# A change to a kernel

A Trainium2 kernel in raw Bass. Each change is traced through the code before it is run; then its result is given, and at the end why.

## The inputs

The reference program's inputs, by name, type and shape:

~~~text
L0_attn_x: float32 [4, 1024, 512]
L0_attn_conv_w: float32 [512, 1, 4]
L0_attn_conv_b: float32 [512]
L0_attn_xproj_w: float32 [160, 512]
L0_attn_dtproj_w: float32 [512, 128]
L0_attn_dtproj_b: float32 [512]
L0_attn_A_log: float32 [512, 16]
L0_attn_D_skip: float32 [512]
L0_ffn_Wg1: float32 [8, 512]
L0_ffn_Wg2: float32 [8, 8]
L0_ffn_Wup: float32 [8, 256, 512]
L0_ffn_bup: float32 [8, 256]
L0_ffn_Wdown: float32 [8, 512, 256]
L0_ffn_bdown: float32 [8, 512]
L0_c: float32 [4, 512]
L0_wmod: float32 [512, 3072]
~~~

## The kernel

This version passes the check below. Parts that the changes do not touch are left out, as marked.

~~~python
import concourse.bass as bass
from concourse import mybir
from contextlib import ExitStack
# ... lines 4 to 9 stand in the diff
    EPS = 1e-5
    ctx = ExitStack()
    with ctx:
        def sb(name, shape, dt=f32):
# ... lines 14 to 25 stand in the diff
        H2H = sb("H2H", [128, 4, FT], f32r)
        H2L = sb("H2L", [128, 4, FT], f32r)
        WUH = sb("WUH", [128, 4, 2048], f32r)
        WUL = sb("WUL", [128, 4, 2048], f32r)
        WD = sb("WD", [128, NM, D])
# ... lines 31 to 38 stand in the diff
        BUPH = sb("BUPH", [128, NM])
        AN = sb("AN", [128, 4, NS])
        CTX = sb("CTX", [128, 4, 4])
        SC = sb("SC", [128, 4, 4])
        MOD = sb("MOD", [128, 5, 4, 4])
        MT1 = sb("MT1", [128, 16])
        MT2 = sb("MT2", [128, 16])
        DGA = sb("DGA", [128, 4, 4])
        WG1 = sb("WG1", [128, 4, NE])
        WG2 = sb("WG2", [NE, NE])
        BDN = sb("BDN", [NE, D])
        ID = sb("ID", [128, 128])
        ONE = sb("ONE", [128, 1])
        MH = sb("MH", [128, 4])
        IO = sb("IO", [128, NE])
# ... lines 54 to 63 stand in the diff
        IX = sb("IX", [128, 2, NE], u32)
        IXF = sb("IXF", [128, 2, NE])
        DM = sb("DM", [128, 2])
        PE1 = sb("PE1", [128, 2])
        P1 = sb("P1", [128, 2])
        P2 = sb("P2", [128, 2])
        S1 = sb("S1", [128, 2, NE])
        S2 = sb("S2", [128, 2, NE])
        STT = sb("STT", [NE, FT])
        banks = [ctx.enter_context(nc.psum_tensor(f"pb{i}", [128, 512], f32)) for i in range(8)]
        DA, HT, RB = banks[0:3], banks[3:5], banks[5:8]
        bscr = nc.dram_tensor("bscr", [NC, NS, CT], f32).ap()
        sscr = nc.dram_tensor("sscr", [2 * NC, NE, FT], f32).ap()
        gscr = nc.dram_tensor("gscr", [4, D], f32).ap()
        sems = {e: ctx.enter_context(nc.semaphore(f"s_{e}")) for e in ("pe", "act", "dve", "pool")}
        queue = {e: [] for e in ("pe", "act", "dve", "pool", "sp")}
        count = {}
        tick = {}
        def after(e, names):
            for name in names:
                s, v = tick[name]
                queue[e].append(lambda eng, s=s, v=v: eng.wait_ge(s, v))
        def op(e, name, fn, *names):
            after(e, names)
            count[e] = count.get(e, 0) + 1
            tick[name] = (sems[e], count[e])
            queue[e].append(lambda eng: fn(eng).then_inc(sems[e], 1))
        def dma(sem, name, dst, src, *names):
            after("sp", names)
            if sem not in sems:
                sems[sem] = ctx.enter_context(nc.semaphore(f"s_{sem}"))
# ... lines 95 to 110 stand in the diff
            for k, (l, r) in enumerate(pairs):
                if k < n - 1:
                    queue["pe"].append(lambda eng, l=l, r=r, k=k: eng.matmul(bank, l, r, start=k == 0, stop=False))
                else:
                    op("pe", name, lambda eng: eng.matmul(bank, l, r, start=n == 1, stop=True))
        def tp(dst, src, name, *names):
            k = src.shape[0]
            op("pe", name, lambda eng: eng.transpose(dst, src, ID[0:k, 0:k]), *names)
        op("pool", "id0", lambda e: e.memset(ID[:], 0.0))
        op("pool", "id", lambda e: e.affine_select(out=ID[:], in_=ID[:], compare_op=ALU.not_equal, fill=1.0, base=0,
                                                   pattern=[[-1, 128]], channel_multiplier=1), "id0")
        op("pool", "one", lambda e: e.memset(ONE[:], 1.0))
        op("pool", "mh", lambda e: e.memset(MH[:], -0.5))
        op("pool", "io", lambda e: e.iota(IO[:], pattern=[[1, NE]], base=0, channel_multiplier=0,
                                          allow_small_or_imprecise_dtypes=True))
        x_v = x.rearrange("(c j p) d -> c p j d", p=128, j=4)
        dma("c", "ctx", CTX[:], ct)
# ... lines 128 to 135 stand in the diff
                dma("c3", "alog", AN[:], alog)
                dma("c4", "xp", XP[:], xpT.rearrange("(k p) e -> p k e", p=128))
                dma("c5", "dtp", DTP[:], dtT)
        dma("c6", "wg1", WG1[:], wg1T.rearrange("(k p) e -> p k e", p=128))
        dma("c7", "wg2", WG2[:], wg2T)
        dma("c8", "bup", BUP[:], bup)
        dma("c9", "bdn", BDN[:], bdn)
        op("act", "sc0", lambda e: e.activation(SC[:], CTX[:], ACT.Tanh, scale=0.5), "ctx")
        op("dve", "sc1", lambda e: e.scalar_tensor_tensor(out=SC[:], in0=SC[:], scalar=1.0, in1=CTX[:], op0=ALU.add,
                                                          op1=ALU.mult), "sc0", "ctx")
        op("dve", "sc", lambda e: e.tensor_scalar(SC[:], SC[:], 0.5, None, ALU.mult), "sc1")
        op("act", "an0", lambda e: e.activation(AN[:], AN[:], ACT.Exp), "alog")
        op("dve", "an", lambda e: e.tensor_scalar(AN[:], AN[:], -1.0, None, ALU.mult), "an0")
        op("dve", "buph", lambda e: e.tensor_scalar(BUPH[:], BUP[:], 0.5, None, ALU.mult), "bup")
        def clamp(src, dst, tmp, name, *names):
            op("dve", name + "a", lambda e: e.tensor_scalar(tmp, src, 0.0, 2.0, ALU.is_ge, ALU.mult), *names)
            op("dve", name + "b", lambda e: e.tensor_scalar(tmp, tmp, -1.0, None, ALU.add), name + "a")
            op("dve", name + "c", lambda e: e.tensor_tensor(dst, src, tmp, ALU.mult), name + "b")
            op("dve", name, lambda e: e.scalar_tensor_tensor(out=dst, in0=dst, scalar=0.25, in1=tmp, op0=ALU.max,
                                                             op1=ALU.mult), name + "c")
        for g in range(5):
            i, bank, free = take()
            for dt in range(4):
                mm(bank[:, dt * 4:dt * 4 + 4], ("modp", g, dt),
                   [(where[g][:, k, dt * 128:dt * 128 + 128], SC[:, k, :]) for k in range(4)],
                   ("wm", g), "sc", *free)
                free = ()
            dst = MOD[:, g].rearrange("p d b -> p (d b)")
            if g in (1, 4):
                op("dve", ("mod", g), lambda e, d=dst, b=bank: e.tensor_scalar(d, b[:, 0:16], 1.0, None, ALU.add),
                   ("modp", g, 3))
            elif g == 2:
                op("dve", ("mod0", g), lambda e, b=bank: e.tensor_copy(MT1[:], b[:, 0:16]), ("modp", g, 3))
                clamp(MT1[:], dst, MT2[:], "ga", ("mod0", g))
                tick[("mod", g)] = tick["ga"]
            else:
                op("dve", ("mod", g), lambda e, d=dst, b=bank: e.tensor_copy(d, b[:, 0:16]), ("modp", g, 3))
            give(i, ("mod", g) if g != 2 else ("mod0", g))
        op("dve", "dga", lambda e: e.tensor_tensor(DGA[:], MOD[:, 2], PV[:, :, 6:7].to_broadcast([128, 4, 4]),
# ... lines 175 to 181 stand in the diff
        dma("gs", "gs", gscr, GR0, "gb")
        def gbload(b):
            w = () if b < 2 else (("to", 4 * (b - 1) - 1, 1),)
            dma(f"gb{b % 2}", ("gb", b), GB[:, b % 2], gscr[b:b + 1, :].to_broadcast([128, D]), "gs", *w)
        gbload(0)
        gbload(1)
        def SA(g, dt, c):
            return MOD[:, g, dt, c // 2:c // 2 + 1]
        def PVc(dt, k):
            return PV[:, dt, k:k + 1]
        dma("wd", "wd", WD[:], wdT.rearrange("(m p) o -> p m o", p=128),
            ("modp", 0, 3), ("modp", 1, 3), ("modp", 2, 3), ("modp", 3, 3))
        def weights():
            th = []
            GV = G[:, 0:4096].rearrange("p (s n) -> p s n", s=2)
            wu_v = wupT.rearrange("(k p) n -> k p n", p=128)
# ... lines 198 to 256 stand in the diff
                       ("A", c, "xn", j), *free)
                    free = ()
            def ev(dt):
# ... lines 260 to 271 stand in the diff
            def conv(dt, k):
# ... lines 273 to 306 stand in the diff
                    CTM[:, a], bank[:, 0:128].rearrange("p (j n) -> p j n", j=4)[:, :, 16:32], ACT.Copy), ("A", c, "ct", 3),
                   *(() if c < 2 else (("acc", c - 2, NS - 1, 3),)))
# ... lines 309 to 341 stand in the diff
                    op("act", ("A", c, "ln", dt), lambda e, dt=dt: e.activation(XN[:, dt], XN[:, dt], ACT.Ln,
                                                                                bias=ONE[:, 0:1]),
                       ("A", c, "ex", dt), "one")
            th.append((4, ln))
            def fin(dt):
# ... lines 347 to 360 stand in the diff
                th.append((1, lambda dt=dt: fin2(dt)))
            return th
        htn = [0]
        htlast = [None, None]
        br_next = [0]
        def want_br(N):
            while br_next[0] <= min(N, NC * NS - 1):
                M = br_next[0]
                c, n = divmod(M, NS)
                if ("bw", c) not in tick or (M >= 2 and ("dbu", *divmod(M - 2, NS), 3) not in tick):
                    return
                w = () if M < 2 else (("dbu", *divmod(M - 2, NS), 3),)
# ... lines 373 to 385 stand in the diff
        def add_term(c, n, j, k):
            acc = ACC[:, c % 2, j]
            s = 1.0 if n < 0 else CTM[:, c % 2, j, n:n + 1]
# ... lines 389 to 441 stand in the diff
        def part_f(c, s):
            th = []
            F = ("F", c, s)
            cs = 2 * c + s
            j0 = 2 * s
# ... lines 447 to 459 stand in the diff
            def tr(dt):
                i, bank, free = take()
                box[dt] = (i, bank)
                for j in range(2):
                    tp(bank[:, j * 128:j * 128 + 128], XN2[:, j, dt * 128:dt * 128 + 128], (*F, "tr", dt, j),
                       (*F, "xn", j), *free)
                    free = ()
            def ev(dt):
                i, bank = box[dt]
                op("act", (*F, "h", dt), lambda e: e.activation(H2F[:, dt], bank[:, 0:FT], ACT.Identity,
                                                                scale=SA(4, dt, c), bias=SA(3, dt, c)),
                   (*F, "tr", dt, 1), ("mod", 4), ("mod", 3), *gfree[0])
                give(i, (*F, "h", dt))
            th.append((.3, lambda: tr(0)))
            for dt in range(4):
                if dt < 3:
                    th.append((.3, lambda dt=dt: tr(dt + 1)))
                th.append((.2, lambda dt=dt: ev(dt)))
            def split():
                pv = () if cs == 0 else (("up", cs - 1, NM - 1),)
                op("dve", (*F, "hh"), lambda e: e.tensor_copy(H2H[:], H2F), (*F, "h", 3), *pv)
                op("pool", (*F, "hl"), lambda e: e.tensor_tensor(H2L[:], H2F, H2H[:].bitcast(f32), ALU.subtract),
                   (*F, "hh"), *pv)
            def r1():
                i, bank, free = take()
                mm(bank[0:NE, 0:FT], (*F, "g1"), [(WG1[:, k], H2F[:, k]) for k in range(4)], "wg1", (*F, "h", 3),
                   *free)
                op("act", (*F, "tg"), lambda e: e.activation(TG, bank[0:NE, 0:FT], ACT.Tanh), (*F, "g1"),
                   *((("fin", cs - 1, 1),) if cs else ()))
                give(i, (*F, "tg"))
            def r2():
                i, bank, free = take()
                for j in range(2):
                    mm(bank[:, j * 8:j * 8 + 8], (*F, "g2", j), [(TG[:, j * 128:j * 128 + 128], WG2[:])], "wg2",
                       (*F, "tg"), *free)
                    free = ()
                op("dve", (*F, "lg"), lambda e: e.tensor_copy(LG[:].rearrange("p j e -> p (j e)"), bank[:, 0:16]),
                   (*F, "g2", 1))
                give(i, (*F, "lg"))
            def r3():
# ... lines 500 to 507 left out
                op("act", (*F, "e1"), lambda e: e.activation(PE1[:], DM[:], ACT.Exp), (*F, "dm"))
            def r4():
                op("dve", (*F, "p0"), lambda e: e.tensor_scalar(P1[:], PE1[:], 1.0, None, ALU.add), (*F, "e1"))
                op("dve", (*F, "p1"), lambda e: e.reciprocal(P1[:], P1[:]), (*F, "p0"))
                op("dve", (*F, "p2"), lambda e: e.tensor_tensor(P2[:], PE1[:], P1[:], ALU.mult), (*F, "p1"))
                for j in range(2):
                    op("dve", (*F, "s1", j), lambda e, j=j: e.tensor_scalar(
                        S1[:, j], IO[:], IXF[:, j, 0:1], P1[:, j:j + 1], ALU.is_equal, ALU.mult), (*F, "p1"),
                       (*F, "ixf"), "io")
                    op("dve", (*F, "s2", j), lambda e, j=j: e.tensor_scalar(
                        S2[:, j], IO[:], IXF[:, j, 1:2], P2[:, j:j + 1], ALU.is_equal, ALU.mult), (*F, "p2"))
                op("dve", (*F, "s"), lambda e: e.tensor_tensor(S1[:], S1[:], S2[:], ALU.add), (*F, "s2", 1),
                   (*F, "s1", 1))
            def r5():
                i, bank, free = take()
                for j in range(2):
                    tp(bank[0:NE, j * 128:j * 128 + 128], S1[:, j], (*F, "st", j), (*F, "s"), *free)
                    free = ()
                pv = () if cs == 0 else (("sw", cs - 1), ("down", cs - 1, 1))
                op("act", (*F, "stt"), lambda e: e.activation(STT[:], bank[0:NE, 0:FT], ACT.Copy), (*F, "st", 1),
                   *pv)
                give(i, (*F, "stt"))
                dma("sw", ("sw", cs), sscr[cs], STT[:], (*F, "stt"))
                for e in range(2):
                    srload(e)
            def srload(e):
                w = (("ys", cs, 2 * (e - 2) + 1),) if e >= 2 else (() if cs == 0 else (("ys", cs - 1, 2 * e + 13),))
                dma(f"sr{e % 2}", ("sr", cs, e), SR[:, e % 2], sscr[cs, e:e + 1, :].to_broadcast([128, FT]),
                    ("sw", cs), *w)
            th.append((.3, split))
            th.append((1.6, r1))
            th.append((.3, r2))
            th.append((.3, r3))
            th.append((.3, r4))
            th.append((.3, r5))
            def up(m):
                i, bank, free = take()
                box["u", m] = (i, bank)
                sl = slice(m * 128, m * 128 + 128)
                pairs = []
                for k in range(4):
                    pairs += [(WUH[:, k, sl], H2H[:, k]), (WUH[:, k, sl], H2L[:, k]), (WUL[:, k, sl], H2H[:, k])]
                mm(bank[:, 0:FT], ("up", cs, m), pairs, (*F, "hh"), (*F, "hl"), ("wlo", 3), *free)
            def act1(m):
# ... lines 552 to 558 stand in the diff
                    out=YS[:, m % 2], in0=bank[:, 0:FT], scalar=BUP[:, m:m + 1], in1=SR[:, (m // 2) % 2],
                    op0=ALU.add, op1=ALU.mult), ("th", cs, m), ("sr", cs, m // 2), *w)
                give(i, ("th", cs, m), ("ys", cs, m))
                if m % 2 and m // 2 + 2 < NE:
                    srload(m // 2 + 2)
            def act2(m):
                op("act", ("t1", cs, m), lambda e: e.activation(TH[:, m % 2], TH[:, m % 2], ACT.Copy, scale=0.5,
                                                                bias=0.5), ("th", cs, m))
                op("pool", ("g", cs, m), lambda e: e.tensor_tensor(GG[:, m], TH[:, m % 2], YS[:, m % 2], ALU.mult),
                   ("t1", cs, m), ("ys", cs, m), (*F, "g1"), (*F, "hl"), (*F, "tr", 3, 1))
            for m in range(NM + 2):
                def step(m=m):
                    if m == 0 and c % 2 == 0 and s == 0 and 0 < c // 2 < 3:
                        gbload(c // 2 + 1)
                    if m < NM:
                        up(m)
                    if 1 <= m <= NM:
                        act1(m - 1)
                    if m >= 2:
                        act2(m - 2)
                th.append((1.3, step))
            def down(j, h):
                if h == 0:
                    i, bank, free = take()
                    box["d", j] = (i, bank)
                    after("pe", ("bdn", (*F, "stt"), *free))
                    queue["pe"].append(lambda eng: eng.matmul(bank[:], STT[:, j * 128:j * 128 + 128], BDN[:],
                                                              start=True, stop=False))
                i, bank = box["d", j]
                after("pe", (("g", cs, 4 * h + 3), "wd"))
                for m in range(4 * h, 4 * h + 4):
                    l, r = GG[:, m, j * 128:j * 128 + 128], WD[:, m]
                    if m < NM - 1:
                        queue["pe"].append(lambda eng, l=l, r=r: eng.matmul(bank[:], l, r, start=False, stop=False))
                    else:
                        op("pe", ("down", cs, j), lambda eng, l=l, r=r: eng.matmul(bank[:], l, r, start=False,
                                                                                   stop=True))
            def post(j):
                i, bank = box["d", j]
                w = (("g", cs, NM - 1),) if j == 0 else (("fin", cs, 0),)
                op("dve", ("to", cs, j), lambda e: e.tensor_tensor(TO, bank[:], GB[:, (c // 2) % 2], ALU.mult),
                   ("down", cs, j), ("gb", c // 2), *w)
                give(i, ("to", cs, j))
                acc = ACC[:, c % 2, j0 + j]
                op("pool", ("fin", cs, j), lambda e: e.tensor_tensor(acc, acc, TO, ALU.add), ("to", cs, j))
                r0 = c * CT + (j0 + j) * 128
                dma(f"o{j0 + j}", ("out", c, j0 + j), out[r0:r0 + 128, :], acc, ("fin", cs, j))
            for j in range(2):
                for h in range(4):
                    th.append((3.4, lambda j=j, h=h: down(j, h)))
                    if j == 1 and h == 1:
                        th.append((.1, lambda: post(0)))
            def last():
                post(1)
                gfree[0] = (("down", cs, 1),)
            th.append((.1, last))
# ... lines 615 to 631 stand in the diff
            for c in (NC - 1,):
                after("sp", (("out", c, j),))
        after("sp", (("bw", NC - 1), ("sw", 2 * NC - 1)))
        block = ctx.enter_context(nc.Block())
        @block.sync
        def _(eng):
            for f in queue["sp"]:
                f(eng)
        @block.gpsimd
        def _(eng):
            for f in queue["pool"]:
                f(eng)
        @block.scalar
        def _(eng):
            for f in queue["act"]:
                f(eng)
        @block.vector
        def _(eng):
            for f in queue["dve"]:
                f(eng)
        @block.tensor
        def _(eng):
            for f in queue["pe"]:
                f(eng)
def kernel(L0_attn_x, L0_attn_conv_w, L0_attn_conv_b, L0_attn_xproj_w, L0_attn_dtproj_w, L0_attn_dtproj_b,
           L0_attn_A_log, L0_attn_D_skip, L0_ffn_Wg1, L0_ffn_Wg2, L0_ffn_Wup, L0_ffn_bup, L0_ffn_Wdown,
           L0_ffn_bdown, L0_c, L0_wmod):
    import numpy as np
    import concourse.bacc as bacc
    from concourse.bass_utils import run_bass_kernel_spmd
    def col(a):
        return np.asarray(a).reshape(4, 128, -1).transpose(1, 0, 2)
    pvec = np.concatenate([col(np.asarray(L0_attn_conv_w).reshape(512, 4)), col(L0_attn_conv_b),
                           col(L0_attn_dtproj_b), col(L0_attn_D_skip)], axis=2)
    ins = {
        "x": np.asarray(L0_attn_x).reshape(T, D),
        "pvec": pvec,
        "alog": col(L0_attn_A_log),
        "ct": col(np.asarray(L0_c).T),
# ... lines 671 to 686 left out
    args.append(nc.dram_tensor("out_0", (T, D), mybir.dt.float32, kind="ExternalOutput").ap())
# ... lines 688 to 690 left out
~~~

## The check

Each version is built for the chip and then run in the instruction-level simulator with its race detector on. The run must end, and the outputs must be finite and agree with the reference within bounds. A version can fail by a data race, a semaphore race, a deadlock, NaN or inf, wrong values, a read of memory that it has not written, or a refusal by the build. The simulator fills memory that was never written with NaN and refuses most reads of bytes that still belong to an earlier tile. The race detector takes semaphore waits and drains, with what follows from them, as order. Queue order serves between TensorE's matmuls and transposes, except in the row-tile case below; on another engine it does not order a compute instruction's write after an earlier compute instruction's read, whatever the distance. It also counts as data races, when nothing orders them, two engines on one PSUM bank and 32-partition quadrant, reads included; two matmuls from different row tiles of one tiling mode into one bank and quadrant; and two Pool instructions in which different Q7 cores both read or both write the same 16 partitions, the cores being counted from each operand's start partition. A wait on an engine's compute instruction covers its earlier compute instructions. Most reads of SBUF or PSUM bytes last written under another tensor's name are refused, padding included.

## Change 1, to the kernel above

~~~diff
--- before.py
+++ after.py
@@ -4,6 +4,7 @@
 T, D, NS, NC = 4096, 512, 16, 8
 CT, FT = 512, 256
 NE, NM = 8, 16
+AHEAD, F_END, A_END = 2, 0.97, 0.9
 def adaln_kernel(nc, x, pvec, alog, ct, wmod, xpT, dtT, wg1T, wg2T, wupT, bup, wdT, bdn, out):
     f32, f32r, u32 = mybir.dt.float32, mybir.dt.float32r, mybir.dt.uint32
     ALU, ACT = mybir.AluOpType, mybir.ActivationFunctionType
@@ -14,12 +15,13 @@
             return ctx.enter_context(nc.sbuf_tensor(name, shape, dt))
         ACC = sb("ACC", [128, 2, 4, D])
         U = sb("U", [128, 4, CT])
-        DEL = sb("DEL", [128, 2, 4, CT])
+        DELP = sb("DELP", [128, 2, 4, CT + 3])
+        DEL = DELP[:, :, :, 3:CT + 3]
         DU = sb("DU", [128, 2, 4, CT])
         BR = sb("BR", [128, 2, CT])
         DB = sb("DB", [128, 3, CT])
         H = sb("H", [128, 2, 4, CT])
-        G = sb("G", [128, 4112])
+        G = sb("G", [128, 4096])
         TH = sb("TH", [128, 2, FT])
         YS = sb("YS", [128, 2, FT])
         SR = sb("SR", [128, 2, FT])
@@ -31,8 +33,6 @@
         GB = sb("GB", [128, 2, D])
         XP = sb("XP", [128, 4, 160])
         DTP = sb("DTP", [128, D])
-        DTT = TH[:].rearrange("p s t -> p (s t)")
-        BCT = DTT
         TO = YS[:].rearrange("p s t -> p (s t)")
         PV = sb("PV", [128, 4, 7])
         BUP = sb("BUP", [128, NM])
@@ -54,10 +54,8 @@
         CTM = sb("CTM", [128, 2, 4, NS])
         ST = sb("ST", [128, NS, 4])
         HC = sb("HC", [128, 4, 3])
-        BS = sb("BS", [128, 4, 6])
-        MV = sb("MV", [128, 4, 2])
-        RS = sb("RS", [128, 4])
-        NMR = sb("NMR", [128, 4])
+        NA = [sb(f"NA{i}", [128, 4, k]) for i, k in enumerate((6, 2, 1, 1))]
+        NF = [sb(f"NF{i}", [128, 2, k]) for i, k in enumerate((6, 2, 1, 1))]
         TG = YS[0:NE, 0, :]
         LG = sb("LG", [128, 2, NE])
         MX = sb("MX", [128, 2, NE])
@@ -95,16 +93,18 @@
             count[sem] = count.get(sem, 0) + 16
             tick[name] = (sems[sem], count[sem])
             queue["sp"].append(lambda eng: eng.dma_start(dst, src).then_inc(sems[sem], 16))
-        ring = {"at": 0, "held": [None] * 3}
-        def take():
-            i = ring["at"] % 3
-            ring["at"] += 1
-            last = ring["held"][i]
-            ring["held"][i] = "open"
+        held = [None] * 3
+        turn = [0]
+        def take(i=None):
+            if i is None:
+                i = 1 + turn[0] % 2
+                turn[0] += 1
+            last = held[i]
+            held[i] = "open"
             assert last != "open"
             return i, RB[i], () if last is None else last
         def give(i, *names):
-            ring["held"][i] = names
+            held[i] = names
         def mm(bank, name, pairs, *names):
             after("pe", names)
             n = len(pairs)
@@ -128,8 +128,9 @@
         dma("c2", "pv", PV[:], pvec)
         wm_v = wmod.rearrange("(k p) (g n) -> g p k n", p=128, g=6)
         WDv = WD[:].rearrange("p (g k) d -> p g k d", g=4)
-        where = [WDv[:, 0], WDv[:, 1], WDv[:, 2], WDv[:, 3], DEL[:, 1], DU[:, 1]]
-        dma("x", ("x", 0), ACC[:, 0], x_v[0])
+        where = [WDv[:, 0], WDv[:, 1], WDv[:, 2], WDv[:, 3], DEL[:, 1], G[:, 0:2048].rearrange("p (k n) -> p k n", k=4)]
+        dma("x", ("x", 0), DU[:, 0], x_v[0])
+        dma("xa", ("xa", 0), ACC[:, 0], x_v[0])
         for g in range(6):
             dma(f"wm{g}", ("wm", g), where[g], wm_v[g])
             if g == 2:
@@ -175,7 +176,7 @@
                                                    ALU.mult), "ga", "pv")
         i, bank, free = take()
         mm(bank[0:4, :], "gbp", [(SC[:, k, :], where[5][:, k, :]) for k in range(4)], ("wm", 5), "sc", *free)
-        GR0, GR1 = G[0:4, 0:D], G[0:4, D:2 * D]
+        GR0, GR1 = G[0:4, 2048:2048 + D], G[0:4, 2048 + D:2048 + 2 * D]
         op("dve", "gb0", lambda e: e.tensor_copy(GR0, bank[0:4, :]), "gbp")
         give(i, "gb0")
         clamp(GR0, GR0, GR1, "gb", "gb0")
@@ -198,59 +199,60 @@
             def quarter(k):
                 s = k % 2
                 w = () if k < 2 else (("wlo", k - 2),)
-                dma(f"wu{s}", ("wu", k), GV[:, s], wu_v[k], *w, ("del", 0, 3), ("A", 0, "u", 3, 0))
+                dma(f"wu{s}", ("wu", k), GV[:, s], wu_v[k], *w, "gs")
                 op("act", ("whi", k), lambda e: e.activation(WUH[:, k], GV[:, s], ACT.Copy), ("wu", k))
                 op("pool", ("wlo", k), lambda e: e.tensor_tensor(WUL[:, k], GV[:, s], WUH[:, k].bitcast(f32),
                                                                  ALU.subtract), ("whi", k), ("wu", k))
             for k in range(4):
                 th.append((4, lambda k=k: quarter(k)))
             return th
-        HM = G[:, 2048:4108].rearrange("p (d t) -> p d t", d=4)
-        XN = G[:, 0:2048].rearrange("p (j d) -> p j d", j=4)
-        def norm_stats(key, tiles, free):
+        def norm_stats(key, tiles, free, BS, MV, RS, NMR):
             n = len(tiles)
             for j, (ap, w) in enumerate(tiles):
                 op("dve", (key, "bs", j), lambda e, j=j, ap=ap: e.bn_stats(BS[:, j], ap), w, *free)
             for j in range(n):
                 op("dve", (key, "mv", j), lambda e, j=j: e.bn_aggr(MV[:, j], BS[:, j]), (key, "bs", j))
             def second():
-                op("pool", (key, "r0"), lambda e: e.tensor_scalar(RS[:, 0:n], MV[:, 0:n, 1], EPS, None, ALU.add),
+                op("pool", (key, "r0"), lambda e: e.tensor_scalar(RS[:, 0:n, 0], MV[:, 0:n, 1], EPS, None, ALU.add),
                    (key, "mv", n - 1))
-                op("pool", (key, "rs"), lambda e: e.tensor_tensor(RS[:, 0:n], RS[:, 0:n], MH[:, 0:n], ALU.pow),
+                op("pool", (key, "rs"), lambda e: e.tensor_tensor(RS[:, 0:n, 0], RS[:, 0:n, 0], MH[:, 0:n], ALU.pow),
                    (key, "r0"))
-                op("pool", (key, "n0"), lambda e: e.tensor_tensor(NMR[:, 0:n], MV[:, 0:n, 0], RS[:, 0:n], ALU.mult),
+                op("pool", (key, "n0"), lambda e: e.tensor_tensor(NMR[:, 0:n, 0], MV[:, 0:n, 0], RS[:, 0:n, 0], ALU.mult),
                    (key, "rs"))
-                op("pool", (key, "nm"), lambda e: e.tensor_scalar(NMR[:, 0:n], NMR[:, 0:n], -1.0, 1.0, ALU.mult,
+                op("pool", (key, "nm"), lambda e: e.tensor_scalar(NMR[:, 0:n, 0], NMR[:, 0:n, 0], -1.0, 1.0, ALU.mult,
                                                                   ALU.mult), (key, "n0"))
             return second
-        prev_norm = [()]
-        gfree = [("gs",)]
+        gfree = [()]
         def part_a(c):
             th = []
             a = c % 2
-            acc = ACC[:, a]
+            HM, XN = DELP[:, a], DU[:, a]
+            DTT, BCT = XN[:, 3], XN[0:32, 2]
+            old = () if c < 2 else (("da", c - 2, NS - 1, 3), ("dbu", c - 2, NS - 1, 3))
+            if c == 1:
+                old = (("modp", 4, 3),)
             if c > 0:
-                th.append((.1, lambda: dma("x", ("x", c), acc, x_v[c], *[("out", c - 2, j) for j in range(4) if c >= 2])))
+                th.append((.1, lambda: dma("x", ("x", c), XN, x_v[c], *old)))
             box = {}
             def stats():
-                box["2"] = norm_stats(("A", c), [(acc[:, j], ("x", c)) for j in range(4)], prev_norm[0])
-                prev_norm[0] = (("A", c, "xn", 3),)
+                box["2"] = norm_stats(("A", c), [(XN[:, j], ("x", c)) for j in range(4)],
+                                      (("A", c - 1, "xn", 3),) if c else (), *NA)
             th.append((1, stats))
             th.append((.1, lambda: box["2"]()))
             def xn(j):
-                op("act", ("A", c, "xn", j), lambda e: e.activation(XN[:, j], acc[:, j], ACT.Identity,
-                                                                    scale=RS[:, j:j + 1], bias=NMR[:, j:j + 1]),
-                   (("A", c), "nm"), *gfree[0])
+                op("act", ("A", c, "xn", j), lambda e: e.activation(XN[:, j], XN[:, j], ACT.Identity,
+                                                                    scale=NA[2][:, j], bias=NA[3][:, j]),
+                   (("A", c), "nm"))
             for j in range(4):
                 th.append((.3, lambda j=j: xn(j)))
             def pad():
                 if c % 2:
-                    op("pool", ("pad", c), lambda e: e.tensor_copy(HM[:, :, 0:3], HC[:]), ("hc", c - 1), *gfree[0])
+                    op("pool", ("pad", c), lambda e: e.tensor_copy(HM[:, :, 0:3], HC[:]), ("hc", c - 1), *old)
                 else:
-                    op("pool", ("pad", c), lambda e: e.memset(HM[:, :, 0:3], 0.0), *gfree[0])
+                    op("pool", ("pad", c), lambda e: e.memset(HM[:, :, 0:3], 0.0), *old)
             th.append((.1, pad))
             def tr(dt):
-                i, bank, free = take()
+                i, bank, free = take(0)
                 box[dt] = (i, bank)
                 for j in range(4):
                     tp(bank[:, j * 128:j * 128 + 128], XN[:, j, dt * 128:dt * 128 + 128], ("A", c, "tr", dt, j),
@@ -260,12 +262,12 @@
                 i, bank = box[dt]
                 op("act", ("A", c, "hm", dt), lambda e: e.activation(HM[:, dt, 3:515], bank[:], ACT.Identity,
                                                                      scale=SA(1, dt, c), bias=SA(0, dt, c)),
-                   ("A", c, "tr", dt, 3), ("mod", 1), ("mod", 0), *gfree[0])
+                   ("A", c, "tr", dt, 3), ("mod", 1), ("mod", 0), *old)
                 give(i, ("A", c, "hm", dt))
                 if dt == 3 and c % 2 == 0:
                     op("pool", ("hc", c), lambda e: e.tensor_copy(HC[:], HM[:, :, 512:515]), ("A", c, "hm", 3),
                        *((("pad", c - 1),) if c > 1 else ()))
-                w = (("utr", c - 1),) if c > 0 else ()
+                w = (("flip", c - 1, -1, 3, 3),) if c > 0 else ()
                 op("act", ("A", c, "u", dt, 3), lambda e: e.activation(U[:, dt], HM[:, dt, 3:515], ACT.Identity,
                                                                        scale=PVc(dt, 3), bias=PVc(dt, 4)),
                    ("A", c, "hm", dt), "pv", *w)
@@ -273,34 +275,32 @@
                 op("dve", ("A", c, "u", dt, k), lambda e: e.scalar_tensor_tensor(
                     out=U[:, dt], in0=HM[:, dt, k:k + 512], scalar=PVc(dt, k), in1=U[:, dt], op0=ALU.mult,
                     op1=ALU.add), ("A", c, "u", dt, k + 1), ("pad", c))
-            th.append((.4, lambda: tr(0)))
             for dt in range(4):
-                if dt < 3:
-                    th.append((.4, lambda dt=dt: tr(dt + 1)))
-                th.append((.4, lambda dt=dt: ev(dt)))
+                th.append((1, lambda dt=dt: tr(dt)))
+                th.append((1, lambda dt=dt: ev(dt)))
             for dp in (0, 2):
                 for k in (2, 1, 0):
                     for dt in (dp, dp + 1):
-                        th.append((.6, lambda dt=dt, k=k: conv(dt, k)))
+                        th.append((1, lambda dt=dt, k=k: conv(dt, k)))
             us = [("A", c, "u", dt, 0) for dt in range(4)]
             def proj():
-                i, bank, free = take()
+                i, bank, free = take(0)
                 mm(bank[0:32, :], ("A", c, "bcp"), [(XP[:, k, 128:160], U[:, k]) for k in range(4)], "xp", *us, *free)
                 box["bc"] = (i, bank)
-                i, bank, free = take()
+            def proj1():
+                i, bank, free = take(0)
                 mm(bank[:], ("A", c, "dtp"), [(XP[:, k, 0:128], U[:, k]) for k in range(4)], *free)
                 box["dt"] = (i, bank)
             def proj2():
                 i, bank = box["bc"]
-                w = ((("A", c - 1, "dz", 3),) if c > 0 else ()) + ((("g", 2 * c - 3, NM - 1),) if c > 1 else ())
-                op("act", ("A", c, "bct"), lambda e: e.activation(BCT[0:32, :], bank[0:32, :], ACT.Copy),
-                   ("A", c, "bcp"), *w)
+                op("act", ("A", c, "bct"), lambda e: e.activation(BCT, bank[0:32, :], ACT.Copy),
+                   ("A", c, "bcp"), ("A", c, "tr", 3, 3))
                 give(i, ("A", c, "bct"))
                 dma("bw", ("bw", c), bscr[c], BCT[0:16, :], ("A", c, "bct"))
             def proj3():
-                i, bank, free = take()
+                i, bank, free = take(0)
                 for j in range(4):
-                    tp(bank[:, j * 32:j * 32 + 32], BCT[0:32, j * 128:j * 128 + 128], ("A", c, "ct", j),
+                    tp(bank[:, j * 32:j * 32 + 32], BCT[:, j * 128:j * 128 + 128], ("A", c, "ct", j),
                        ("A", c, "bct"), *free)
                     free = ()
                 op("act", ("ctm", c), lambda e: e.activation(
@@ -309,33 +309,30 @@
                 give(i, ("ctm", c))
             def proj4():
                 i, bank = box["dt"]
-                op("act", ("A", c, "dtt"), lambda e: e.activation(DTT, bank[:], ACT.Copy), ("A", c, "dtp"),
-                   ("bw", c), ("A", c, "ct", 3))
+                op("act", ("A", c, "dtt"), lambda e: e.activation(DTT, bank[:], ACT.Copy), ("A", c, "dtp"))
                 give(i, ("A", c, "dtt"))
-            th.append((4, proj))
+            th.append((2, proj))
             th.append((1, proj2))
             th.append((1, proj3))
-            th.append((3, proj4))
+            th.append((2, proj1))
+            th.append((1, proj4))
             def dz(dt):
-                i, bank, free = take()
+                i, bank, free = take(0)
                 box["z", dt] = (i, bank)
                 mm(bank[:], ("A", c, "dz", dt), [(DTP[:, dt * 128:dt * 128 + 128], DTT)], "dtp",
                    ("A", c, "dtt"), *free)
             def sp(dt):
                 i, bank = box["z", dt]
                 op("act", ("A", c, "ab", dt), lambda e: e.activation(XN[:, dt], bank[:], ACT.Abs, bias=PVc(dt, 5)),
-                   ("A", c, "dz", dt))
-                w = () if c < 2 else (("dbu", c - 2, NS - 1, 3),)
+                   ("A", c, "dz", dt), *((("bw", c), ("A", c, "ct", 3)) if dt == 2 else ()))
                 op("dve", ("A", c, "m", dt), lambda e: e.tensor_scalar(DEL[:, a, dt], bank[:], PVc(dt, 5), 0.0,
                                                                        ALU.add, ALU.max), ("A", c, "ab", dt),
-                   *(() if c < 2 else (("da", c - 2, NS - 1, 3),)), *((("modp", 4, 3),) if c == 1 else ()))
+                   ("A", c, "u", dt, 0))
                 give(i, ("A", c, "ab", dt), ("A", c, "m", dt))
                 op("act", ("A", c, "ex", dt), lambda e: e.activation(XN[:, dt], XN[:, dt], ACT.Exp, scale=-1.0),
                    ("A", c, "ab", dt))
-            th.append((1, lambda: dz(0)))
             for dt in range(4):
-                if dt < 3:
-                    th.append((1, lambda dt=dt: dz(dt + 1)))
+                th.append((1, lambda dt=dt: dz(dt)))
                 th.append((1, lambda dt=dt: sp(dt)))
             def ln():
                 for dt in range(4):
@@ -347,14 +344,12 @@
                 op("pool", ("del", c, dt), lambda e: e.tensor_tensor(DEL[:, a, dt], DEL[:, a, dt], XN[:, dt],
                                                                      ALU.add), ("A", c, "ln", dt), ("A", c, "m", dt))
             def fin2(dt):
-                w = () if c < 2 else (("dbu", c - 2, NS - 1, 3),)
                 op("dve", ("du", c, dt), lambda e: e.scalar_tensor_tensor(
                     out=DU[:, a, dt], in0=DEL[:, a, dt], scalar=SA(2, dt, c), in1=U[:, dt], op0=ALU.mult,
-                    op1=ALU.mult), ("del", c, dt), *w)
+                    op1=ALU.mult), ("del", c, dt))
                 op("act", ("ud", c, dt), lambda e: e.activation(U[:, dt], U[:, dt], ACT.Copy,
                                                                 scale=DGA[:, dt, c // 2:c // 2 + 1]),
                    ("du", c, dt), "dga", ("A", c, "dtp"))
-                gfree[0] = (("del", c, 3), ("A", c, "u", 3, 0))
             for dt in range(4):
                 th.append((1, lambda dt=dt: fin(dt)))
             for dt in range(4):
@@ -373,13 +368,13 @@
                 dma(f"br{M % 2}", ("br", c, n), BR[:, M % 2], bscr[c, n:n + 1, :].to_broadcast([128, CT]),
                     ("bw", c), *w)
                 br_next[0] += 1
-        def flip(c, n, j, src, ready):
+        def flip(c, n, j, src, *ready):
             k = htn[0] % 2
             htn[0] += 1
             w = () if htlast[k] is None else (htlast[k],)
             for dt in range(4):
                 tp(HT[k][:, dt * 128:dt * 128 + 128], src[:, dt, j * 128:j * 128 + 128], ("flip", c, n, j, dt),
-                   ready, *w)
+                   *ready, *w)
                 w = ()
             htlast[k] = ("acc", c, n, j)
             return k
@@ -389,53 +384,70 @@
             op("dve", ("acc", c, n, j), lambda e: e.scalar_tensor_tensor(out=acc, in0=HT[k][:], scalar=s, in1=acc,
                                                                          op0=ALU.mult, op1=ALU.add),
                ("flip", c, n, j, 3), ("ctm", c) if n < 0 else ("acc", c, n - 1, j))
-        def scan_chunk(c, th):
-            total = sum(w for w, _ in th)
-            done, at = 0.0, 0
-            a = c % 2
+        def load_acc(c):
+            dma("xa", ("xa", c), ACC[:, c % 2], x_v[c], *[("out", c - 2, j) for j in range(4) if c >= 2])
+        def feed(c, k):
+            if k >= 4 * NS:
+                c, k = c + 1, k - 4 * NS
+            if c == NC or ("da", c, k // 4, k % 4) in tick or ("del", c, k % 4) not in tick:
+                return
+            n, dt = divmod(k, 4)
+            a, kk = c % 2, (c * NS + n) * 4 + dt
+            want_br(c * NS + n)
+            w = () if kk < 3 else (("scan", *divmod((kk - 3) // 4, NS), (kk - 3) % 4),)
+            op("act", ("da", c, n, dt), lambda e: e.activation(DA[kk % 3][:], DEL[:, a, dt], ACT.Exp,
+                                                               scale=AN[:, dt, n:n + 1]), ("del", c, dt), "an", *w)
+            op("pool", ("dbu", c, n, dt), lambda e: e.tensor_tensor(DB[:, kk % 3], DU[:, a, dt],
+                                                                    BR[:, (c * NS + n) % 2], ALU.mult),
+               ("du", c, dt), ("br", c, n), *w)
+        def scan(c, n, dt):
+            kk = (c * NS + n) * 4 + dt
+            ini = 0.0 if c % 2 == 0 else ST[:, n, dt:dt + 1]
+            w = () if c * NS + n < 2 else (("flip", *divmod(c * NS + n - 2, NS), 3, 3),)
+            op("dve", ("scan", c, n, dt), lambda e: e.tensor_tensor_scan(
+                H[:, n % 2, dt], DA[kk % 3][:], DB[:, kk % 3], ini, ALU.mult, ALU.add), ("da", c, n, dt),
+               ("dbu", c, n, dt), *w, *((("st", c - 1, n),) if c % 2 else ()))
+        def scan_chunk(c, streams, until):
+            sums = [sum(w for w, _ in th) for th in streams]
+            done, at = [0.0] * len(streams), [0] * len(streams)
+            def background(part):
+                for i, th in enumerate(streams):
+                    while at[i] < len(th) and done[i] < sums[i] * min(1.0, part / until[i]):
+                        th[at[i]][1]()
+                        done[i] += th[at[i]][0]
+                        at[i] += 1
             ks = {}
-            for j in range(4):
-                ks[j] = flip(c, -1, j, U, ("ud", c, 3))
-                add_term(c, -1, j, ks[j])
+            for k in range(AHEAD):
+                feed(c, k)
+            ks[0] = flip(c, -1, 0, U, ("ud", c, 3), ("xa", c))
+            for n in range(NS):
+                for q in range(4):
+                    feed(c, 4 * n + q + AHEAD)
+                    if q == 0:
+                        want_br(c * NS + n + 1)
+                    scan(c, n, q)
+                    add_term(c, n - 1, q, ks[q])
+                    if q < 3:
+                        ks[q + 1] = flip(c, n - 1, q + 1, U if n == 0 else H[:, (n - 1) % 2], ("scan", c, n - 1, 3)
+                                         if n else ("ud", c, 3))
+                    else:
+                        ks[0] = flip(c, n, 0, H[:, n % 2], ("scan", c, n, 3))
+                    if q == 1 and n > 0 and c % 2 == 0:
+                        state(c, n - 1)
+                    background((4 * n + q + 1) / 64)
+            background(9)
+            for k in range(AHEAD):
+                feed(c, 4 * NS + k)
+            for q in range(4):
+                add_term(c, NS - 1, q, ks[q])
+                if q < 3:
+                    ks[q + 1] = flip(c, NS - 1, q + 1, H[:, (NS - 1) % 2], ("scan", c, NS - 1, 3))
+            if c % 2 == 0:
+                state(c, NS - 1)
             tick[("utr", c)] = tick[("flip", c, -1, 3, 3)]
-            for n in range(NS + 1):
-                if n < NS:
-                    want_br(c * NS + n + 1)
-                for q in range(4):
-                    if n < NS:
-                        dt = q
-                        kk = (c * NS + n) * 4 + dt
-                        p, s = kk % 3, kk % 3
-                        o = lambda back, nm: () if kk < back else ((nm, *divmod((kk - back) // 4, NS), (kk - back) % 4),)
-                        op("act", ("da", c, n, dt), lambda e, dt=dt, n=n, p=p: e.activation(
-                            DA[p][:], DEL[:, a, dt], ACT.Exp, scale=AN[:, dt, n:n + 1]), ("del", c, dt), "an",
-                           *o(3, "scan"))
-                        op("pool", ("dbu", c, n, dt), lambda e, dt=dt, n=n, s=s: e.tensor_tensor(
-                            DB[:, s], DU[:, a, dt], BR[:, (c * NS + n) % 2], ALU.mult), ("du", c, dt), ("br", c, n),
-                           *o(3, "scan"))
-                        ini = 0.0 if c % 2 == 0 else ST[:, n, dt:dt + 1]
-                        w = () if c * NS + n < 2 else (("flip", *divmod(c * NS + n - 2, NS), 3, 3),)
-                        op("dve", ("scan", c, n, dt), lambda e, dt=dt, n=n, p=p, s=s, ini=ini: e.tensor_tensor_scan(
-                            H[:, n % 2, dt], DA[p][:], DB[:, s], ini, ALU.mult, ALU.add), ("da", c, n, dt),
-                           ("dbu", c, n, dt), *w, *((("st", c - 1, n),) if c % 2 else ()))
-                    if n > 0:
-                        add_term(c, n - 1, q, ks[q])
-                        if q < 2:
-                            ks[q + 2] = flip(c, n - 1, q + 2, H[:, (n - 1) % 2], ("scan", c, n - 1, 3))
-                    if q == 3 and n < NS:
-                        for j in (0, 1):
-                            ks[j] = flip(c, n, j, H[:, n % 2], ("scan", c, n, 3))
-                        if c % 2 == 0:
-                            op("act", ("st", c, n), lambda e, n=n: e.activation(ST[:, n], H[:, n % 2, :, CT - 1],
-                                                                                ACT.Copy), ("scan", c, n, 3))
-                    goal = total * min(1.0, (n * 4 + q + 1) / 62)
-                    while at < len(th) and done < goal:
-                        th[at][1]()
-                        done += th[at][0]
-                        at += 1
-            while at < len(th):
-                th[at][1]()
-                at += 1
+        def state(c, n):
+            op("act", ("st", c, n), lambda e: e.activation(ST[:, n], H[:, n % 2, :, CT - 1], ACT.Copy),
+               ("scan", c, n, 3))
         XN2 = G[:, 0:1024].rearrange("p (j d) -> p j d", j=2)
         H2F = G[:, 1024:2048].rearrange("p (d t) -> p d t", d=4)
         GG = G[:, 0:4096].rearrange("p (m t) -> p m t", m=NM)
@@ -447,13 +459,12 @@
             box = {}
             def stats():
                 box["2"] = norm_stats(F, [(ACC[:, c % 2, j0 + j], ("acc", c, NS - 1, j0 + j)) for j in range(2)],
-                                      prev_norm[0])
-                prev_norm[0] = ((*F, "xn", 1),)
+                                      () if cs == 0 else (("F", *divmod(cs - 1, 2), "xn", 1),), *NF)
             th.append((.7, stats))
             th.append((.3, lambda: box["2"]()))
             def xn(j):
                 op("act", (*F, "xn", j), lambda e: e.activation(XN2[:, j], ACC[:, c % 2, j0 + j], ACT.Identity,
-                                                                scale=RS[:, j:j + 1], bias=NMR[:, j:j + 1]),
+                                                                scale=NF[2][:, j], bias=NF[3][:, j]),
                    (F, "nm"), *gfree[0])
             for j in range(2):
                 th.append((.4, lambda j=j: xn(j)))
@@ -552,7 +563,7 @@
                 i, bank = box["u", m]
                 w = () if cs * NM + m < 2 else (("g", *divmod(cs * NM + m - 2, NM)),)
                 if m < 2:
-                    w += (("A", min(c + 1, NC - 1), "dz", 3),) + ((("fin", cs - 1, 1),) if cs else ())
+                    w += (("fin", cs - 1, 1),) if cs else ()
                 op("act", ("th", cs, m), lambda e: e.activation(TH[:, m % 2], bank[:, 0:FT], ACT.Tanh, scale=0.5,
                                                                 bias=BUPH[:, m:m + 1]), ("up", cs, m), "buph", *w)
                 op("dve", ("ys", cs, m), lambda e: e.scalar_tensor_tensor(
@@ -615,17 +626,17 @@
             return th
         for _, t in part_a(0):
             t()
-        gfree[0] = (("del", 0, 3), ("A", 0, "u", 3, 0))
         for c in range(NC):
-            th = []
             if c == 0:
-                th += weights()
-                th.append((.1, lambda: gfree.__setitem__(0, (("wlo", 2), ("wlo", 3)))))
+                f = weights() + [(.1, lambda: gfree.__setitem__(0, (("wlo", 2), ("wlo", 3))))]
             else:
-                th += part_f(c - 1, 0) + part_f(c - 1, 1)
-            if c + 1 < NC:
-                th += part_a(c + 1)
-            scan_chunk(c, th)
+                f = part_f(c - 1, 0) + part_f(c - 1, 1)
+            if 0 < c < NC - 1:
+                f.append((.1, lambda c=c: load_acc(c + 1)))
+            elif c == 0:
+                load_acc(1)
+            a = part_a(c + 1) if c + 1 < NC else []
+            scan_chunk(c, [f, a], [F_END, A_END])
         for _, t in part_f(NC - 1, 0) + part_f(NC - 1, 1):
             t()
         for j in range(4):
~~~

### Trace

1. Hunks in order.
- New constants `AHEAD, F_END, A_END`.
- `DELP` [128,2,4,515] replaces `DEL`; `DEL` becomes columns 3..514 of it. `G` shrinks to 4096.
- `DTT`/`BCT` leave `TH`.
- Norm scratch is split into `NA` and `NF`.
- `take(i)`: bank 0 of `RB` on request, otherwise banks 1 and 2 in turn.
- `where[5]` moves to `G[:, 0:2048]`; x goes to `DU[:, 0]` and also by "xa" to `ACC`. `GR0`/`GR1` move to `G` columns 2048..3071.
- `quarter` waits "gs".
- Part A: `HM = DELP[:, a]`, `XN = DU[:, a]`, `DTT = XN[:, 3]`, `BCT = XN[0:32, 2]`; waits on `old`.
- `sp`, `fin2`, `proj*` get changed waits.
- `scan_chunk` is rewritten with `feed`, `scan`, `state`, `background`.
- Part F uses `NF`; the `TH` wait on "dz" is dropped; the driver has two streams.

2. Space. `DELP` adds 2*4*3*4 = 96 bytes per partition, `G` gives back 64, and the scratch adds 2*10*4 = 80 while the old 2nd to 4th arrays go. Dropping BS, MV, RS, NMR (24+8+4+4 = 40 words, 160 bytes) against NA 40 words and NF 20 words gives a net growth of about 112 bytes. Small growth; no sum needed.

3. Banks. Can `assert last != "open"` fire? Stream A takes bank 0 and gives it before the next `take(0)`: `tr`, `ev`; `proj`, `proj2`; `proj3` gives inside; `proj1`, `proj4`; `dz`, `sp`. Stream F alternates banks 1 and 2: `up(m)` opens while m-1 is open, then `act1(m-1)` gives. `down(1,0)` opens while bank d0 is open, and `post(0)` follows. At most two are open at once, in turn order. Closed.

4. Initial buffers. `wm5` lands in `G[:, 0:2048]`; "gbp" reads it, then "gb0", "gb" and DMA "gs" follow. `quarter` waits "gs", which covers both halves. `DEL[:, 1]` holds wm4: its reader ("modp",4,3) is in `old` for c = 1, carried by the x DMA, `pad` and `ev`. Closed.

5. `DU[:, a]` as `XN`. xn(j) works in place after "nm", which follows all bn_stats. `BCT` is written after ("A",c,"tr",3,3), so all transposes have read `XN`. `DTT` is written by the ACT instruction after that one, so the wait covers it too. ab(2) overwrites `BCT` after "bw" and "ct" 3; ab(3) overwrites `DTT` after dz(3). `du` writes `DU` after `del` has read `XN`. For c >= 2, `old` waits dbu(c-2,15,3), the last reader of `DU[:, a]`, and da(c-2,15,3), the last reader of `DEL[:, a]`. Closed.

6. `HM` now shares bytes with `DEL`. Readers of `HM[:, dt]`: u(dt,3) on ACT, three convs on DVE, and on Pool `op("pool", ("hc", c), ... HC[:], HM[:, :, 512:515])`, when c is even. The new writer is
`op("dve", ("A", c, "m", dt), ... DEL[:, a, dt] ...)`, covering HM columns 3..514 and therefore columns 512..514 of every dt. It waits ("A",c,"ab",dt) and ("A",c,"u",dt,0). The u chain covers the convs and ACT. Does anything make m wait for "hc"?

7. Trace c = 0, run whole before any `scan_chunk`. Pool queue: id0, id, one, mh, io, r0, rs, n0, nm, pad(0), hc(0), then del(0,0). The chain to m(0,0):
- conv waits u and ("pad",0), whose Pool tick is one below hc(0).
- "bcp" and "dtp" on PE wait the u's and the bank.
- "bct", the ctm copy and "dtt" on ACT wait PE ticks.
- dz(0) waits "dtp" DMA and "dtt"; ab(0) waits dz(0).
- ex waits ab.

None waits a Pool tick at or above hc(0). del(0,0) is later on Pool, but m(0,0) comes before it: del waits m, not the other way. All four m's are issued before any DVE wait on `del` (the first is in fin2). On the SP side, "bw" waits only "bct". No transitive path from hc(0) to m(0,dt) exists.

8. Would a later chunk close it? For c = 2, hc(2) sits in the Pool queue among the dbu(1,...) instructions, and the scans on DVE wait those before reaching m(2,0), so ordering comes for free there. Chunk 0 has no scans around it. In the old code HM lay in `G`, apart from `DEL`, and its reuse was guarded by ("del",c,3), which is after hc on Pool. In time hc is likely to finish far earlier than m, but elapsed time is not order to the detector. DVE and Pool are separate engines that meet only through semaphores, as the Trainium skill's architecture overview states.

9. Remaining places. `feed` at k: da/dbu wait scan(kk-3); with AHEAD 2 that scan is already issued, so no cycle. Cross-chunk feeds at n = 15, q = 2 need `du` of the next chunk; `a` has finished by part 0.9 (58/64), so the ticks exist. u(c+1) waits flip(c,-1,3,3), issued at n = 0, q = 2, before stream A reaches `ev`. `load_acc(c+1)` waits out(c-1,j), issued in the same stream earlier; flip(c,-1,0) waits ("xa",c). BR reuse waits dbu of M-2. Closed.

10. Weighing: control flow, banks and values look sound. The one open access is the Pool read of `HM[:, :, 512:515]` by hc(0) against the DVE writes m(0,0..3) into the same bytes of `DELP[:, 0]`, with no wait path on any schedule. The forecast is a data race report on `DELP` in chunk 0.

Verdict before the run: it fails with a data race (chance of passing: 6 in 100).

### Result

The version failed with a data race.

~~~text
RaceCondition: Single-core race (core 0)
WRITE(DELP) without proper synchronization with prior op READ(DELP) which is Pool instruction #16, but this WRITE is only synchronized with Pool instructions through #15.
Prior Instruction I-1049 :  PL TensorCopy wait:S[s_act]>=13 out=[dt.float32@HC_set:[[12, 128], [1, 12]]] in=[dt.float32@DELP_set+512:[[4120, 128], [515, 4], [1, 3]]]  update:S[s_pool]++1
Current Instruction I-10275 : DVE TensorScalarPtr wait:S[s_dve]>=32 out=[dt.float32@DELP_set+3:[[4120, 128], [1, 512]]] in=[dt.float32@pb5_set:[[512, 128], [1, 512]], dt.float32@PV_set+5:[[28, 128], [1, 1]], 0] op0=AluOpType.add reverse0=False op1=AluOpType.max reverse1=False apply_transpose=False is_tensor_scalar_addr=False is_scalar_tensor_tensor=False is_tensor_tensor_scan=False negate_second_output=False  update:S[s_dve]++1
~~~

## Trying a fix

Steps 6, 7 and 10 found it: Pool instruction #16, I-1049, is `hc(0)`, which reads `DELP` from element 512 of each dt row. DVE I-10275 is `m(0,0)`, writing from element 3 and ordered only through Pool #15, `pad(0)`. `m` must wait for `hc` on even chunks. `load_acc(1)` also names no wait on "xa" 0.

~~~diff
--- before.py
+++ after.py
@@ -328,5 +328,5 @@
                 op("dve", ("A", c, "m", dt), lambda e: e.tensor_scalar(DEL[:, a, dt], bank[:], PVc(dt, 5), 0.0,
                                                                        ALU.add, ALU.max), ("A", c, "ab", dt),
-                   ("A", c, "u", dt, 0))
+                   ("A", c, "u", dt, 0), *(("hc", c),) * (c % 2 == 0))
                 give(i, ("A", c, "ab", dt), ("A", c, "m", dt))
                 op("act", ("A", c, "ex", dt), lambda e: e.activation(XN[:, dt], XN[:, dt], ACT.Exp, scale=-1.0),
@@ -386,5 +386,5 @@
                ("flip", c, n, j, 3), ("ctm", c) if n < 0 else ("acc", c, n - 1, j))
         def load_acc(c):
-            dma("xa", ("xa", c), ACC[:, c % 2], x_v[c], *[("out", c - 2, j) for j in range(4) if c >= 2])
+            dma("xa", ("xa", c), ACC[:, c % 2], x_v[c], ("xa", c - 1), *[("out", c - 2, j) for j in range(4) if c >= 2])
         def feed(c, k):
             if k >= 4 * NS:
~~~

On even chunks every `m` now follows the Pool read of `HM`; odd chunks have no `hc`. The sync queue waits for "xa" c-1 before it issues the next "xa", so the wait in `flip(c, -1, 0)` cannot be met by increments of a later load. Both waits name operations issued earlier, so no cycle arises, and no memory is added. The rewritten scan order may still hide another missing edge, but its reuse of `H`, `DA`, `DB` and `DU` traces as closed. Chance of passing: 82 in 100.

The patched version passed the check.

The pass confirms the wait on `hc` for even chunks, which cures the reported race. The patched version was not run on a chip. For the added `("xa", c - 1)`, neither a fault there nor its need is proven. By the code, from c = 2 the waits on `out` already supply the order.

## Why change 1 failed

What decides the case is that engines are ordered only by semaphores, as the Trainium skill's architecture overview has it, and that a wait on an engine's compute instruction covers its compute instructions up to that count and not the next one. In the passing kernel `HM` lay in `G`, apart from `DEL`, and reuse of `G` after chunk 0 waited for `("del", 0, 3)`, later than `hc` on Pool.

The wait added to m is a real cure: the read must complete before the write. On a chip the order is equally missing without it; a late `hc` would hand chunk 1 wrong conv history. The long chain of work before m makes that improbable, and it was not run.

The trace in hindsight. The forecast was right, and by the real cause. Step 6 decided it by setting the Pool read of columns 512 to 514 against m's write, and step 7 by showing that the wait chain stops at `pad`, one Pool tick below `hc`. Two details are loose, without effect on the verdict. Step 5 calls the writer of `DTT` the ACT instruction after the `BCT` write, but the `("ctm", c)` copy stands between them; the wait still covers it, since it comes later on ACT. Step 2 first says that the old 2nd to 4th scratch arrays go, but all four do, as its next sentence counts.

The pass of the patched version settles, for the simulator, the doubts that steps 3, 4 and 5 closed: bank turns and the shared `DU` and `G` bytes. It also shows no deadlock. Step 9 saw that `flip(c, -1, 0)` waits for `("xa", c)`, but did not ask whether the increments of `load_acc(1)` could help to fill that count; the patched version orders them by a wait. Nor does the pass test step 8: the patch gives chunk 2 the wait on `hc` as well, and whether that chunk would have been ordered without it was not run.

To carry over. When a buffer is moved onto another's bytes, list every reader of the old contents on every engine, small edge copies included, and check that each new writer's waits, directly or through other waits, cover that instruction itself (for a compute instruction, a wait on a later compute instruction of its engine does) and not merely the one before it.
